# A change to a kernel

A Trainium2 kernel in raw Bass. Each change is traced through the code before it is run; then its result is given, and at the end why.

## The inputs

From the reference program:

~~~python
kernel_name = 'mk_sandwich_d1_jaxref_r4_b2c2d7'
_drawn_inputs = setup_inputs
def setup_inputs(seed: int=0):
    np.random.seed(seed)
    _w = jnp.asarray
    def _L0_attn_setup():
        import jax, jax.numpy as jnp
        import numpy as np
        import math
        B, T, D = (4, 1024, 512)
        H = 16
        HD = D // H
        L = 64
        K_TOP = 4
        key = jax.random.key(seed)
        ks = jax.random.split(key, 10)
        lim = 1.0 / math.sqrt(D)
        u = lambda k, shape: jax.random.uniform(k, shape, jnp.float32, -lim, lim)
        return {'hidden_states': jax.random.normal(ks[0], (B, T, D), jnp.float32), 'Wq': u(ks[1], (D, D)), 'bq': u(ks[2], (D,)), 'Wk': u(ks[3], (D, D)), 'bk': u(ks[4], (D,)), 'Wv': u(ks[5], (D, D)), 'bv': u(ks[6], (D,)), 'Wo': u(ks[7], (D, D)), 'bo': u(ks[8], (D,)), 'latent_keys': jax.random.normal(ks[9], (L, D), jnp.float32) * 0.1}
    _L0_attn_in = _L0_attn_setup()
    def _L0_ffn_setup():
        import jax, jax.numpy as jnp
        import numpy as np
        D_MODEL = 512
        D_EXPERT = 2048
        EPS = 1e-08
        def ternary_quant(w):
            scale = jnp.mean(jnp.abs(w)) + EPS
            q = jnp.clip(jnp.round(w / scale), -1.0, 1.0) * scale
            return w + jax.lax.stop_gradient(q - w)
        key = jax.random.key(seed)
        k_x, k_up, k_gate, k_down = jax.random.split(key, 4)
        std_in = 1.0 / np.sqrt(D_MODEL)
        std_exp = 1.0 / np.sqrt(D_EXPERT)
        return {'x': jax.random.normal(k_x, (4, 512, D_MODEL), dtype=jnp.float32), 'W_up': jax.random.normal(k_up, (D_EXPERT, D_MODEL), dtype=jnp.float32) * std_in, 'W_gate': jax.random.normal(k_gate, (D_EXPERT, D_MODEL), dtype=jnp.float32) * std_in, 'W_down': jax.random.normal(k_down, (D_MODEL, D_EXPERT), dtype=jnp.float32) * std_exp}
    _L0_ffn_in = _L0_ffn_setup()
    _d = {'L0_attn_hidden_states': _L0_attn_in['hidden_states'], 'L0_attn_Wq': _L0_attn_in['Wq'], 'L0_attn_bq': _L0_attn_in['bq'], 'L0_attn_Wk': _L0_attn_in['Wk'], 'L0_attn_bk': _L0_attn_in['bk'], 'L0_attn_Wv': _L0_attn_in['Wv'], 'L0_attn_bv': _L0_attn_in['bv'], 'L0_attn_Wo': _L0_attn_in['Wo'], 'L0_attn_bo': _L0_attn_in['bo'], 'L0_attn_latent_keys': _L0_attn_in['latent_keys'], 'L0_ffn_W_up': _L0_ffn_in['W_up'], 'L0_ffn_W_gate': _L0_ffn_in['W_gate'], 'L0_ffn_W_down': _L0_ffn_in['W_down']}
    _x0 = _d['L0_attn_hidden_states']
    _d['L0_attn_hidden_states'] = jax.random.normal(jax.random.fold_in(jax.random.key(seed), 1), (2, 2048, 512), dtype=_x0.dtype)
    del _x0
    return _d
def setup_inputs(seed=0):
    import zlib
    import numpy as np
    out = dict(_drawn_inputs(seed))
    spreads = {}
    factors = {'L0_attn_bq': 3.303}
    for name, (base, spread) in spreads.items():
        noise = np.random.default_rng([zlib.crc32(name.encode()), seed]).standard_normal(out[name].shape)
        drawn = base * np.exp(spread * noise) if base else spread * noise
        out[name] = jnp.asarray(drawn.astype(out[name].dtype))
    for name, factor in factors.items():
        out[name] = (out[name] * factor).astype(out[name].dtype)
    return out
~~~

## The kernel

This version passes the check below. Parts that the changes do not touch are left out, as marked.

~~~python
from contextlib import ExitStack
import concourse.bass as bass
from concourse import mybir
ALU = mybir.AluOpType
ACT = mybir.ActivationFunctionType
AX = mybir.AxisListType
F32 = mybir.dt.float32
F16 = mybir.dt.float16
U32 = mybir.dt.uint32
RMAX = bass.bass_isa.ReduceOp.max
RADD = bass.bass_isa.ReduceOp.add
P = 128
D = 512
KD = D // P
H = 16
HD = D // H
NL = 64
TOPK = 4
E = 2048
NE = E // P
TT = 4
CH = TT * P
PADS = 8 - TOPK
LW = NL + PADS
EPS = 1e-5
# ... lines 26 to 29 left out
WS = 2.0 ** 13
AS = 2.0 ** 5
PROJ = AS / (XS * WS)
# ... lines 33 to 69 stand in the diff
        def sb(name, shape, dt=F32):
            return ctx.enter_context(nc.sbuf_tensor(name, shape, dt))
        def sem(name):
            return ctx.enter_context(nc.semaphore(name))
        TU = sb("TU", [P, KD * E], F16)
        TG = sb("TG", [P, KD * E], F16)
        TD = sb("TD", [P, NE * D], F16)
        tu = TU[:, :].rearrange("p (k e) -> p k e", k=KD)
        tg = TG[:, :].rearrange("p (k e) -> p k e", k=KD)
        td = TD[:, :].rearrange("p (j d) -> p j d", j=NE)
        wT = [[sb(f"w{w}_{s}", [P, KD, D], F16) for s in ("hi", "lo")] for w in ("q", "v", "o")]
        latL = [sb(f"latL_{s}", [P, KD, 2 * NL], F16) for s in ("hi", "lo")]
        latV = [sb(f"latV_{s}", [P, H // 2, HD], F16) for s in ("hi", "lo")]
        bo_b = sb("bo_b", [P, D])
# ... lines 84 to 87 left out
        x1_kept = sb("x1_kept", [P, D])
        nby_kept = sb("nby_kept", [P, 1])
# ... lines 90 to 94 left out
        X1T = sb("X1T", [P, 2, KD, CH], F16)
# ... lines 96 to 109 left out
        mvf = sb("mvf", [P, 2, 2])
# ... lines 111 to 113 left out
        vaf = sb("vaf", [P, 2])
# ... lines 115 to 118 left out
        rcf = sb("rcf", [P, 2])
        nb1 = sb("nb1", [P, TT])
        nbx = sb("nbx", [P, 2])
        nby, nby_last = sb("nby", [P, TT]), sb("nby_last", [P, TT])
        nbf = sb("nbf", [P, 2])
# ... lines 124 to 142 left out
        tota = sb("tota", [P, 3])
        sw = sb("sw", [P, 3])
        hw = sb("hw", [P, 3])
# ... lines 146 to 151 stand in the diff
        def csem(name, n):
            PER[name] = n
            return sem(name)
        x_in_loaded = csem("x_in_loaded", 16)
        x_res_loaded = [sem(f"x_res_loaded{t}") for t in range(TT)]
        out_stored = [sem(f"out_stored{t}") for t in range(TT)]
        ln1_stats, ln1_mean, ln1_var, ln1_rstd, ln1_bias = (sem(f"ln1_{n}") for n in ("stats", "mean", "var", "rstd", "bias"))
        xn1_ready = sem("xn1_ready")
        x_hi, x_lo, x_t = sem("x_hi"), sem("x_lo"), [sem(f"x_t{s}") for s in range(2)]
        q_done, q32_ready, q_hi, q_lo = sem("q_done"), sem("q32_ready"), sem("q_hi"), sem("q_lo")
        v_read = sem("v_read")
        kept, nby_saved = sem("kept"), sem("nby_saved")
# ... lines 164 to 173 left out
        ln2_stats, ln2_mean, ln2_var, ln2_rstd, ln2_bias = (sem(f"ln2_{n}") for n in ("stats", "mean", "var", "rstd", "bias"))
        xn2_ready = sem("xn2_ready")
        x1_hi, x1_lo, x1_t = sem("x1_hi"), sem("x1_lo"), [sem(f"x1_t{s}") for s in range(2)]
        ug_done, tanh_ready, t1_ready, h32_ready = sem("ug_done"), sem("tanh_ready"), sem("t1_ready"), sem("h32_ready")
# ... lines 178 to 184 stand in the diff
        own_wait_pe = sem("own_wait_pe")
        aw_loaded = [sem(f"aw_loaded{n}") for n in range(7)]
        w_loaded = [sem(f"w_loaded{n}") for n in range(24)]
# ... lines 188 to 191 left out
        asum_done, tot_ready, tota_ready, tern_step = (sem(n) for n in ("asum_done", "tot_ready", "tota_ready", "tern_step"))
# ... lines 193 to 196 left out
        FREED = {"Q": (q32_ready, KD), "L": (l_ready, 8),
                 "DN": (f_sum, TT), "WT": (wt_lo, 3 * KD), "VW": (a32_ready, KD), "WO": (y_ready, TT)}
        def wait(eng, s, c, per, n):
            v = c * per + max(n, 0)
            if not isinstance(v, int) or v > 0:
                eng.wait_ge(s, v)
# ... lines 203 to 217 left out
        ASUM_DVE = (0, 1, 2, 3)
# ... lines 219 to 225 left out
        out_buf = [Lr[:, :, :].rearrange("p h l -> p (h l)")[:, D * s:D * s + D] for s in range(2)]
        def residual(is_last):
            return x_in if is_last else x1
        def split_buffers(kind, c, t):
            if kind == "first" and c == 0:
                return (qaT[t // 2][:, :, :].rearrange("p k t -> p (k t)").bitcast(F32)[:, (t % 2) * D:(t % 2 + 1) * D],
                        PT[:, 0, 2 * t:2 * t + 2, :].rearrange("p k t -> p (k t)"))
            if kind == "first" and c == 1:
                return xn[:, :], X1T[:, t // 2, 2 * (t % 2):2 * (t % 2) + 2, :].rearrange("p k t -> p (k t)")
            return xn[:, :], halves[:, t % 2, :]
# ... lines 236 to 249 left out
        WSCALE = (0, 2, 3)
        block = ctx.enter_context(nc.Block())
        @block.sync
        def _(sp):
# ... lines 254 to 271 left out
            sp.dma_start(raw_a[1].rearrange("p (m d) -> p m d", m=KD), Wv.rearrange("(m p) d -> p m d", p=P)).then_inc(aw_loaded[1], 16)
            sp.dma_start(raw_a[2].rearrange("p (m d) -> p m d", m=KD), Wo.rearrange("(m p) d -> p m d", p=P)).then_inc(aw_loaded[2], 16)
            load_ffn(1, Wg, *range(8))
            sp.dma_start(bo_b[:, :], bo.rearrange("(a d) -> a d", a=1).broadcast_to([P, D])).then_inc(aw_loaded[6], 16)
            def body(i, kind, att, ffn, nxt):
                def s1(t):
                    wait(sp, x_lo, i + 1, TT, t + 1)
                    sp.sem_inc(own_wait_sp, 1)
                    wait(sp, v_read, i, 1, 1)
                    sp.sem_inc(own_wait_sp, 1)
                    transpose_rows(XT, t, split_buffers(kind, 1, t)[1], x_t)
                def t2(c, t):
                    wait(sp, x1_lo, i + c, TT, t + 1)
                    sp.sem_inc(own_wait_sp, 1)
                    wait(sp, ug_done, i + c, NE, 0)
                    sp.sem_inc(own_wait_sp, 1)
                    if kind == "first" and t == 0:
                        for s in range(2):
                            sp.wait_ge(x_t[s], 64)
                    transpose_rows(X1T, t, halves[:, t % 2, :], x1_t)
                def pt(t):
                    wait(sp, p_lo, i, TT, t + 1)
                    sp.sem_inc(own_wait_sp, 1)
                    wait(sp, vw_done, i, KD, 0)
                    sp.sem_inc(own_wait_sp, 1)
                    sp.dma_start_transpose(PT[:, :, :, t * P:(t + 1) * P].rearrange("p s k t -> p (s k) t"),
                                           halves[:, :, :].rearrange("p s d -> p (s d)")).then_inc(p_t, 16)
                def out(t):
                    wait(sp, out_ready, i - 1, TT, t + 1)
                    sp.dma_start(chunk(ov, i - 1)[:, t, :], out_buf[t % 2]).then_inc(out_stored[t], 16)
                def reload(t):
# ... lines 303 to 309 stand in the diff
                    sp.wait_ge(tern_ready, q + 1)
                    sp.dma_start(stages[2][q], Wd.rearrange("(a p) (b e) -> a b p e", p=P, b=2)[q // 2, q % 2]).then_inc(w_loaded[16 + q], 16)
                if nxt:
                    wait(sp, xn1_ready, i, TT, TT)
                    sp.dma_start(x_in[:, :, :], chunk(xv, i + 1)).then_inc(x_in_loaded, 16)
                if kind == "first":
# ... lines 316 to 321 left out
                    sp.wait_ge(tp_done, 16)
                    for t in range(TT):
                        sp.dma_start(x1[:, t, :], xv[0, :, t, :]).then_inc(x_res_loaded[t], 16)
# ... lines 325 to 351 left out
        def _(pe):
            def body(i, kind, att, ffn, nxt):
                plan = plans[kind]
                j = i - 1
                def bank_of(what, c, n):
                    bank, before = plan[(what, c, n)]
# ... lines 358 to 362 left out
                def weights(w):
                    pe.wait_ge(aw_loaded[w], 16)
                    for m in range(KD):
                        bank = bank_of("WT", 0, KD * w + m)
# ... lines 367 to 395 left out
                def q(m):
                    bank = bank_of("Q", 0, m)
# ... lines 398 to 403 left out
                def logits(*tiles):
                    banks = {(t, b): ring[:, bank_of("L", 0, 2 * t + b), :].rearrange("p (a s q l) -> p a s q l", a=2, s=2, q=2)
                             for t in tiles for b in range(2)}
                    if kind == "first" and 0 in tiles:
                        pe.wait_ge(lat_lo, 1)
                    for g in range(KD):
                        if 0 in tiles:
                            wait(pe, q_lo, i, KD, g + 1)
                        for t in tiles:
                            for n, (a, c) in enumerate(((0, 0), (0, 1), (1, 0))):
                                for b in range(2):
                                    rows = slice(64 * b, 64 * b + 64)
                                    last = pe.matmul(banks[t, b][:, g // 2, :, g % 2, :], qaT[a][rows, g, t * P:(t + 1) * P],
                                                     latL[c][rows, g, :].rearrange("p (s l) -> p s l", s=2),
                                                     start=(n == 0), stop=(n == 2))
                                    if g == KD - 1 and n == 2:
                                        last.then_inc(l_done, 1)
                def v(m):
                    if m == 0 and kind == "first":
                        pe.wait_ge(wt_lo, 3 * KD)
                    last = project(1, bank_of("VW", 0, m), m, False)
                    if m == KD - 1:
                        last.then_inc(v_read, 1)
                def weigh(a):
# ... lines 428 to 433 left out
                    for n, (b, c) in enumerate(((0, 0), (0, 1), (1, 0))):
                        for r in range(4):
                            for s in range(2):
                                rows = slice(64 * s, 64 * s + 64)
                                last = pe.matmul(ring[32 * r:32 * r + 32, banks[s], :], latV[b][rows, 4 * a + r, :],
                                                 PT[rows, c, 4 * a + r, :], start=False, stop=(n == 2), skip_group_check=True)
                                if n == 2 and r == 3:
                                    last.then_inc(vw_done, 1)
                def wo(t):
                    bank = bank_of("WO", 0, t)
                    n = 0
                    for k in range(KD):
                        if t == 0:
                            wait(pe, a_lo, i, KD, k + 1)
                        for a, b in ((0, 0), (0, 1), (1, 0)):
                            n += 1
# ... lines 450 to 466 stand in the diff
                        if t == 0:
                            wait(pe, h_lo, j, NE, e + 1)
                        for a in range(2):
                            last = pe.matmul(ring[:, bank, :], hT[:, a, e, t * P:(t + 1) * P], td[:, e, :],
                                             start=(e == 0 and a == 0), stop=(e == NE - 1 and a == 1))
                    last.then_inc(dn_done, 1)
                if kind == "first":
# ... lines 474 to 476 left out
                if att:
                    for m in range(KD):
                        q(m)
                if kind == "first":
                    ternary(0)
                    ternary(1)
                if kind == "first":
                    logits(0, 1)
                    weights(1)
                    after = {3: [(weights, 2)], 5: [(logits, 2)], 8: [(logits, 3)], 15: [(v, 0)],
                             17: [(v, 1)], 19: [(v, 2)], 21: [(v, 3), (weigh, 0), (weigh, 1)],
                             23: [(wo, 0), (wo, 1), (wo, 2), (wo, 3)]}
                    for n in range(24):
                        if n >= 2:
                            ternary(n)
# ... lines 492 to 518 stand in the diff
            def body(i, kind, att, ffn, nxt):
                plan = plans[kind]
                j = i - 1
                def blocks(what, c, n):
                    return ring[:, plan[(what, c, n)][0], :].rearrange("p (k b) -> p k b", k=KD)
                def s1_rows(c, t):
                    wait(act, ln1_bias, i + c, 1, 1)
                    if kind == "first" and c == 0:
                        pass
                    elif t:
                        wait(act, x_lo, i + c, TT, t)
                    elif kind != "first":
                        wait(act, x1_lo, i - 1, TT, TT)
                    rows, half = split_buffers(kind, c, t)
                    act.activation(rows, x_in[:, t, :], ACT.Identity, scale=rs1[:, t:t + 1],
                                   bias=nb1[:, t:t + 1]).then_inc(xn1_ready, 1)
# ... lines 535 to 542 left out
                    act.activation(half[:, 0:D], rows, ACT.Copy).then_inc(x_hi, 1)
                def t2_rows(c, t):
                    wait(act, ln2_bias, i + c, TT, t + 1)
                    if t:
                        wait(act, x1_lo, i + c, TT, t)
                    elif nxt:
                        wait(act, x_lo, i + 1, TT, TT)
                    else:
                        wait(act, x1_lo, i - 1, TT, TT)
                    act.activation(xn[:, :], residual(kind == "last" and c == 0)[:, t, :], ACT.Identity, scale=rsx[:, t % 2:t % 2 + 1],
                                   bias=nbx[:, t % 2:t % 2 + 1]).then_inc(xn2_ready, 1)
                    wait(act, xn2_ready, i + c, TT, t + 1)
                    if t >= 2:
                        wait(act, x1_t[t % 2], i + c, 32, 16)
                    elif kind == "mid":
                        wait(act, x_t[t % 2], i + 1, 32, 32)
                    else:
                        wait(act, p_t, i, 16 * TT, 16 * TT)
                    act.activation(halves[:, t % 2, 0:D], xn[:, :], ACT.Copy).then_inc(x1_hi, 1)
                def weights_hi(w):
                    if w < 2:
                        act.wait_ge(scales, w + 1)
                    for m in range(KD):
                        act.wait_ge(wt_done, KD * w + m + 1)
                        act.activation(wT[w][0][:, :, m * P:(m + 1) * P], blocks("WT", 0, KD * w + m), ACT.Copy,
                                       scale=up[:, WSCALE[w]:WSCALE[w] + 1]).then_inc(wt_hi, 1)
                def latL_hi():
                    act.wait_ge(lat_done, 1)
                    act.wait_ge(zeroed, 1)
                    for hh in range(4):
                        rows = slice(HD * hh, HD * hh + HD)
                        last = act.activation(latL[0][rows, :, (hh % 2) * NL:(hh % 2 + 1) * NL],
                                              ug[rows, 0, 0:KD * NL].rearrange("p (g l) -> p g l", g=KD), ACT.Copy,
                                              scale=up[rows, 1:2])
                    last.then_inc(lat_hi, 1)
                def latV_hi():
                    for hh in range(2):
                        rows = slice(NL * hh, NL * hh + NL)
# ... lines 581 to 584 left out
                def abs_sum(*pieces):
                    for n in pieces:
                        act.wait_ge(w_loaded[n], 16)
                        before = n - len(ASUM_DVE)
# ... lines 589 to 606 left out
                def q(m):
# ... lines 608 to 612 left out
                    act.activation(p32[:, m % 2, :], ring[:, plan[("Q", 0, m)][0], :], ACT.Identity,
                                   scale=PROJ, bias=bqs[:, m:m + 1]).then_inc(q32_ready, 1)
# ... lines 615 to 617 left out
                def logits(*tiles):
                    for t in tiles:
                        for b in range(2):
                            wait(act, l_done, i, 8, 2 * t + b + 1)
                            if b == 0:
                                wait(act, p_ready, i, TT, t - 1)
                            act.activation(Lb[:, t % 2, :, :].rearrange("p (a b c) l -> p a b c l", a=2, b=2)[:, :, b, :, 0:NL],
                                           ring[:, plan[("L", 0, 2 * t + b)][0], :].rearrange("p (a c l) -> p a c l", a=2, c=4),
                                           ACT.Copy, scale=clo[:, 0:1]).then_inc(l_ready, 1)
# ... lines 627 to 632 left out
                def probs_hi(t):
# ... lines 634 to 636 left out
                    for s in range(2):
                        if t == 0 and ffn:
                            wait(act, x1_t[s], i - 1, 32, 32)
                    act.activation(halves[:, 0, :], Pb, ACT.Copy, scale=PS).then_inc(p_hi, 1)
                def vw(m):
# ... lines 642 to 646 left out
                    act.activation(p32[:, m % 2, :], ring[:, plan[("VW", 0, m)][0], :], ACT.Identity,
                                   scale=PROJ, bias=bvs[:, m:m + 1]).then_inc(a32_ready, 1)
# ... lines 649 to 651 left out
                def keep_residual():
                    wait(act, x1_ready, i, TT, 0)
                    wait(act, f_sum, j, TT, 0)
                    act.activation(x1_kept[:, :], x1[:, TT - 1, :], ACT.Copy).then_inc(kept, 1)
                def tanh(e):
                    wait(act, ug_done, j, NE, e + 1)
                    wait(act, h32_ready, j, NE, e - 1)
                    act.activation(ugt[:, e % 2, :], ug[:, 2 * (e % 2), :], ACT.Tanh, scale=cu[:, 0:1]).then_inc(tanh_ready, 1)
                def hidden_hi(e):
                    wait(act, h32_ready, j, NE, e + 1)
# ... lines 662 to 670 stand in the diff
                    weights_hi(0)
                    latL_hi()
                    abs_sum(4, 5, 6, 7)
# ... lines 674 to 679 stand in the diff
                    evict_ternary(1)
                    weights_hi(1)
                    after = {0: [(exp4, 0), (abs_sum, 8)], 1: [(exps, 0), (abs_sum, 9, 10)], 2: [(abs_sum, 11, 12)],
                             3: [(abs_sum, 13, 14)], 4: [(abs_sum, 15), (weights_hi, 2), (latV_hi,)], 5: [(probs_hi, 0), (exp4, 1)], 6: [(logits, 2), (exps, 1)],
# ... lines 684 to 690 stand in the diff
                        if n + 1 + AHEAD in BELOW_ACT:
                            sign(n + 1 + AHEAD)
                        for f, *a in after.get(n, ()):
                            f(*a)
                    return
                for e in range(NE):
                    if ffn:
                        tanh(e)
                        if e:
# ... lines 700 to 706 stand in the diff
                    if e in (3, 6, 11, 15):
                        exp4((3, 6, 11, 15).index(e))
                    if e in (5, 9, 13):
                        exps((5, 9, 13).index(e))
                    if e == 7:
                        probs_hi(0)
                        logits(2)
                    if e == 11:
                        probs_hi(1)
                        logits(3)
                    if e == 15:
                        probs_hi(2)
                if ffn:
                    hidden_hi(NE - 1)
                if att:
# ... lines 722 to 749 stand in the diff
            pool.memset(id32[:, :], 0.0).then_inc(id_zeroed, 1)
            pool.memset(nh[:, :], -0.5).then_inc(consts, 1)
            pool.wait_ge(id_zeroed, 1)
# ... lines 753 to 778 left out
            def body(i, kind, att, ffn, nxt):
                j = i - 1
                def low_q(m):
                    wait(pool, q_hi, i, KD, m + 1)
                    pool.tensor_tensor(qaT[1][:, m, :], p32[:, m % 2, :], qaT[0][:, m, :], ALU.subtract).then_inc(q_lo, 1)
                def low_a(m):
                    wait(pool, a_hi, i, KD, m + 1)
                    pool.tensor_tensor(qaT[1][:, m, :], p32[:, m % 2, :], qaT[0][:, m, :], ALU.subtract).then_inc(a_lo, 1)
                def shift(t):
                    wait(pool, replaced, i, TT, t + 1)
                    buf = Lb[:, t % 2, :, 0:NL]
                    pool.tensor_tensor(buf, buf, v8[:, t % 2, :, 0:1].broadcast_to([P, H, NL]), ALU.subtract).then_inc(shifted, 1)
                def normalise(t):
# ... lines 792 to 794 left out
                    pool.tensor_tensor(Pb.rearrange("p (h l) -> p h l", h=H), Lb[:, t % 2, :, 0:NL],
                                       r4[:, t % 2, :].rearrange("p (h a) -> p h a", a=1).broadcast_to([P, H, NL]),
                                       ALU.mult).then_inc(p_ready, 1)
                def hidden_lo(e):
                    wait(pool, h_hi, j, NE, e + 1)
                    pool.tensor_tensor(hT[:, 1, e, :], ugt[:, 2 + e % 2, :], hT[:, 0, e, :], ALU.subtract).then_inc(h_lo, 1)
                def rstd_y(t):
# ... lines 802 to 807 stand in the diff
                    all_sum(0)
                if att:
                    for m in range(KD):
                        low_q(m)
                        if kind == "first" and m == 2:
                            all_maxima(1)
                if kind == "first":
                    after = {0: [(shift, 0)], 3: [(normalise, 0)], 5: [(all_sum, 1), (shift, 1)], 7: [(normalise, 1)],
                             8: [(shift, 2)], 10: [(normalise, 2)], 12: [(shift, 3), (normalise, 3), (all_sum, 2), (ln1_rstd_of, i + 1)],
                             23: [(low_a, 0), (low_a, 1), (low_a, 2), (low_a, 3), (rstd_y, 0), (rstd_y, 1),
                                  (rstd_x, 0, 0), (rstd_x, 0, 1), (rstd_y, 2), (rstd_y, 3), (rstd_x, 0, 2), (rstd_x, 0, 3)]}
                    for n in range(24):
                        if n + 1 + AHEAD < 24:
                            below(n + 1 + AHEAD)
                        for f, *a in after.get(n, ()):
                            f(*a)
                    return
                for e in range(NE):
                    if ffn:
                        hidden_lo(e)
                    if not att:
                        continue
                    if e in (2, 6, 10, 14):
                        shift((2, 6, 10, 14).index(e))
                    if e in (4, 8, 12):
                        normalise((4, 8, 12).index(e))
                if nxt:
                    ln1_rstd_of(i + 1)
                if att:
# ... lines 837 to 848 stand in the diff
                    rstd_x(0, 0)
# ... lines 850 to 861 stand in the diff
            def maxima(src, s, v, col):
                dve.wait_ge(aw_loaded[s], v)
                dve.tensor_reduce(mx[:, col:col + 1], src, AX.X, ALU.max, apply_absolute_value=True).then_inc(mx_ready, 1)
            def powers(g):
                cols, one = slice(2 * g, 2 * g + 2), slice(g, g + 1)
                at = 6 * g
                dve.wait_ge(ma_ready, g + 1)
                dve.tensor_scalar(sc[:, cols], ma[:, cols], TINY, None, ALU.max).then_inc(sc_step, 1)
                dve.wait_ge(sc_step, at + 1)
                dve.tensor_scalar(sc[:, cols].bitcast(U32), sc[:, cols].bitcast(U32), 0x7F800000, None,
                                  ALU.bitwise_and).then_inc(sc_step, 1)
                dve.wait_ge(sc_step, at + 2)
                dve.reciprocal(inv[:, cols], sc[:, cols]).then_inc(sc_step, 1)
                dve.tensor_tensor(clo[:, one], sc[:, 2 * g:2 * g + 1], sc[:, 2 * g + 1:2 * g + 2], ALU.mult).then_inc(sc_step, 1)
                dve.wait_ge(sc_step, at + 4)
                dve.tensor_scalar(up[:, cols], inv[:, cols], WS, None, ALU.mult)
                dve.tensor_scalar(upb[:, one], inv[:, 2 * g:2 * g + 1], AS, None, ALU.mult).then_inc(sc_step, 1)
                dve.tensor_scalar(clo[:, one], clo[:, one], (float(HD) ** -0.5, 1.0)[g] / (AS * WS), None, ALU.mult).then_inc(sc_step, 1)
                dve.wait_ge(sc_step, at + 6)
                dve.tensor_scalar((bqs, bvs)[g][:, :], (bqc, bvc)[g][:, :], upb[:, one], None, ALU.mult).then_inc(scales, 1)
            def abs_sum(n):
                dve.wait_ge(w_loaded[n], 16)
                dve.tensor_reduce(asum[:, n:n + 1], stages[n // 8][n % 8], AX.X, ALU.add, apply_absolute_value=True).then_inc(own_asum, 1)
# ... lines 885 to 888 left out
            def tern_scale_of(w):
                dve.wait_ge(tota_ready, w + 1)
                dve.tensor_scalar(sw[:, w:w + 1], tota[:, w:w + 1], 1.0 / (E * D), QEPS, ALU.mult, ALU.add).then_inc(tern_step, 1)
                dve.wait_ge(tern_step, w + 1)
                dve.tensor_scalar(hw[:, w:w + 1], sw[:, w:w + 1], 0.5, None, ALU.mult)
                dve.tensor_scalar(nhw[:, w:w + 1], sw[:, w:w + 1], -0.5, None, ALU.mult).then_inc(tern_scale, 1)
                dve.wait_ge(tern_scale, w + 1)
            def ternarise(n):
# ... lines 897 to 901 left out
                elif n in BELOW_ACT:
# ... lines 903 to 905 left out
                dve.scalar_tensor_tensor(out=tern[n], in0=stages[w][q], scalar=hw[:, w:w + 1], in1=tern[n],
                                         op0=ALU.is_gt, op1=ALU.min if n in BELOW_ACT else ALU.subtract).then_inc(tern_ready, 1)
            def ffn_scales():
                dve.tensor_scalar(cu[:, :], sw[:, 0:1], 0.5 / XS, None, ALU.mult)
                dve.tensor_tensor(cf[:, 0:1], sw[:, 0:1], sw[:, 1:2], ALU.mult).then_inc(tern_step, 1)
                dve.wait_ge(tern_step, 4)
# ... lines 912 to 917 stand in the diff
                def blocks(what, c, n):
                    return ring[:, plan[(what, c, n)][0], :].rearrange("p (k b) -> p k b", k=KD)
                def ln1_stat(c):
# ... lines 921 to 930 left out
                    dve.tensor_scalar(va1[:, :], mv1[:, :, 1], XS ** -2, EPS * XS ** -2, ALU.mult, ALU.add).then_inc(ln1_var, 1)
                def ln1_biases(c):
                    wait(dve, ln1_rstd, i + c, 1, 1)
                    dve.scalar_tensor_tensor(out=nb1[:, :], in0=mv1[:, :, 0], scalar=-1.0, in1=rs1[:, :],
                                             op0=ALU.mult, op1=ALU.mult).then_inc(ln1_bias, 1)
                def s1_lo(c, t):
                    wait(dve, x_hi, i + c, TT, t + 1)
                    rows, half = split_buffers(kind, c, t)
                    dve.tensor_tensor(half[:, D:2 * D], rows, half[:, 0:D], ALU.subtract).then_inc(x_lo, 1)
                def weights_lo(w):
                    for m in range(KD):
                        dve.wait_ge(wt_hi, KD * w + m + 1)
                        dve.scalar_tensor_tensor(out=wT[w][1][:, :, m * P:(m + 1) * P], in0=blocks("WT", 0, KD * w + m),
                                                 scalar=up[:, WSCALE[w]:WSCALE[w] + 1],
                                                 in1=wT[w][0][:, :, m * P:(m + 1) * P],
                                                 op0=ALU.mult, op1=ALU.subtract).then_inc(wt_lo, 1)
                def keep_bias():
                    dve.tensor_copy(nby_kept[:, :], nby[:, TT - 1:TT]).then_inc(nby_saved, 1)
                def latL_lo():
                    dve.wait_ge(lat_hi, 1)
                    for hh in range(4):
                        rows = slice(HD * hh, HD * hh + HD)
# ... lines 953 to 957 left out
                def latV_lo():
                    dve.wait_ge(lat_hi, 2)
                    for hh in range(2):
                        rows = slice(NL * hh, NL * hh + NL)
# ... lines 962 to 992 left out
                def replace(t, b):
                    wait(dve, v8_ready, i, TT, t + 1)
                    wait(dve, p_raw, i, TT, t)
                    if ffn and t == 0 and b == 0:
                        for o in (2, 3):
                            wait(dve, out_stored[o], j, 16, 0)
# ... lines 999 to 1003 left out
                def sums(t):
                    wait(dve, e4_ready, i, TT, t + 1)
                    dve.tensor_reduce(s4[:, t % 2, :], d4[:, t % 2, :, :], AX.X, ALU.add).then_inc(sum_ready, 1)
# ... lines 1007 to 1009 left out
                def select(t):
                    wait(dve, e_ready, i, TT, t + 1)
                    buf = Lb[:, t % 2, :, 0:NL]
                    dve.scalar_tensor_tensor(out=buf, in0=Lr[:, :, 0:NL], scalar=HIT, in1=buf,
                                             op0=ALU.is_equal, op1=ALU.mult).then_inc(p_raw, 1)
                def probs_lo(t):
                    wait(dve, p_hi, i, TT, t + 1)
                    dve.scalar_tensor_tensor(out=halves[:, 1, :], in0=Pb, scalar=PS, in1=halves[:, 0, :],
                                             op0=ALU.mult, op1=ALU.subtract).then_inc(p_lo, 1)
                def f_a(t):
                    s = t % 2
                    wait(dve, dn_done, j, TT, t + 1)
                    dve.bn_stats(stf[:, s, :], ring[:, plan[("DN", -1, t)][0], :]).then_inc(f_stats, 1)
                    wait(dve, f_stats, j, TT, t + 1)
# ... lines 1024 to 1050 stand in the diff
                    if kind == "first" and t == 0:
                        dve.wait_ge(aw_loaded[6], 16)
                        dve.wait_ge(lat_lo, 2)
                    wait(dve, x1_ready, i, TT, t - 1)
                    dve.scalar_tensor_tensor(out=row[:, s, :], in0=ring[:, plan[("WO", 0, t)][0], :], scalar=clo[:, 1:2],
                                             in1=bo_b[:, :], op0=ALU.mult, op1=ALU.add).then_inc(y_ready, 1)
# ... lines 1057 to 1062 left out
                    dve.tensor_scalar(vay[:, s:s + 1], mvy[:, s, 1:2], EPS, None, ALU.add).then_inc(y_var, 1)
                def y_b(t):
# ... lines 1065 to 1071 left out
                    dve.scalar_tensor_tensor(out=buf, in0=row[:, s, :], scalar=rsy[:, s:s + 1], in1=buf, op0=ALU.mult, op1=ALU.add).then_inc(x1_ready, 1)
                    dve.tensor_scalar((nby_last if kind == "last" else nby)[:, t:t + 1], mvy[:, s, 0:1], rsy[:, s:s + 1], -1.0, ALU.mult, ALU.mult)
# ... lines 1074 to 1079 left out
                    dve.tensor_scalar(vax[:, s:s + 1], mvx[:, s, 1:2], XS ** -2, EPS * XS ** -2, ALU.mult, ALU.add).then_inc(ln2_var, 1)
# ... lines 1081 to 1151 left out
                for e in range(NE):
# ... lines 1153 to 1156 left out
                    if att:
                        for f, *a in AFTER[e]:
                            f(*a)
                if att:
                    probs_lo(2)
                if nxt:
                    ln1_stat(1)
                if att:
                    select(3)
                if nxt:
                    ln1_biases(1)
                if ffn:
                    f_a(0)
# ... lines 1170 to 1183 stand in the diff
                    y_b(0)
                    y_b(1)
                    y_c(0, 0)
# ... lines 1187 to 1189 left out
                    t2_lo(0, 0)
                    y_b(2)
                    t2_lo(0, 1)
# ... lines 1193 to 1204 stand in the diff
_INS = ["L0_attn_hidden_states", "L0_attn_Wq", "L0_attn_bq", "L0_attn_Wv", "L0_attn_bv", "L0_attn_Wo", "L0_attn_bo",
        "L0_attn_latent_keys", "L0_ffn_W_up", "L0_ffn_W_gate", "L0_ffn_W_down"]
def kernel(**inputs):
# ... lines 1208 to 1222 left out
~~~

## The check

Each version is built for the chip and then run in the instruction-level simulator with its race detector on. The run must end, and the outputs must be finite and agree with the reference within bounds. A version can fail by a data race, a semaphore race, a deadlock, NaN or inf, wrong values, a read of memory that it has not written, or a refusal by the build. The simulator fills memory that was never written with NaN and refuses most reads of bytes that still belong to an earlier tile.

## Change 1, to the kernel above

~~~diff
--- before.py
+++ after.py
@@ -33,37 +33,32 @@
 PS = 2.0 ** 11
 HS = 2.0 ** -26
 TINY = 2.0 ** -100
-def pe_order(kind):
-    att, ffn = kind != "tail", kind != "first"
-    o = []
+def ring_jobs(kind):
+    q = [("Q", 0, m) for m in range(KD)]
+    v = [("VW", 0, m) for m in range(KD)]
+    wo = [("WO", 0, t) for t in range(TT)]
+    lg = [("L", 0, n) for n in range(2 * TT)]
+    dn = [("DN", -1, t) for t in range(TT)]
+    wt = [("WT", 0, n) for n in range(3 * KD)]
     if kind == "first":
-        o += [("WT", 0, n) for n in range(KD)]
-    if att:
-        o += [("Q", 0, m) for m in range(KD)]
-        o += [("L", 0, n) for n in range(4)]
-        if kind == "first":
-            o += [("WT", 0, n) for n in range(KD, 3 * KD)]
-        o += [("L", 0, n) for n in range(4, 8)]
-    down = [("DN", -1, t) for t in range(TT)] if ffn else []
-    early = {"first": 0, "mid": 2, "last": 1, "tail": 4}[kind]
-    o += down[:early]
-    if att:
-        o += [("VW", 0, m) for m in range(KD)]
-        o += down[early:early + 1]
-        o += [("WO", 0, t) for t in range(TT)]
-        o += down[early + 1:]
-    return o
+        jobs = wt[:4] + q + lg[:4] + wt[4:] + lg[4:] + v + wo
+        return list(zip(jobs, [0, 1, 2, 3] * 7 + [1, 2, 3, 0]))
+    if kind == "mid":
+        jobs = q + lg + [v[0], v[1], dn[0], dn[1], v[2], v[3], dn[2]] + wo + [dn[3]]
+        return list(zip(jobs, [2, 3, 0, 1] + [2, 3, 0, 1] * 2 + [0, 1, 2, 3, 2, 3, 0, 1, 2, 3, 0, 1]))
+    if kind == "last":
+        jobs = q + lg + [v[0], v[1], dn[0], v[2], v[3], dn[1]] + wo + [dn[2], dn[3]]
+        return list(zip(jobs, [2, 3, 0, 1] + [2, 3, 0, 1] * 2 + [0, 1, 2, 3, 2, 0, 1, 3, 2, 0, 1, 3]))
+    return list(zip(dn, [2, 0, 1, 3]))
 def ring_plan(kind):
-    if kind == "first":
-        seq = pe_order(kind)
-        shift = -len(seq) % 4
-        return {job: ((n + shift) % 4, seq[n - 4] if n >= 4 else None) for n, job in enumerate(seq)}
-    if kind == "tail":
-        before = [(w, c - 1, n) for w, c, n in pe_order("last")[-4:]]
-    else:
-        before = [("WO", -1, 1), ("WO", -1, 2), ("WO", -1, 3), ("DN", -2, 3)]
-    seq = before + pe_order(kind)
-    return {seq[n]: (n % 4, seq[n - 4]) for n in range(4, len(seq))}
+    user, plan = {}, {}
+    if kind != "first":
+        for (w, c, n), bank in ring_jobs("last" if kind == "tail" else "mid"):
+            user[bank] = (w, c - 1, n)
+    for job, bank in ring_jobs(kind):
+        plan[job] = (bank, user.get(bank))
+        user[bank] = job
+    return plan
 def build(nc, x, Wq, bq, Wv, bv, Wo, bo, lat, Wu, Wg, Wd, out):
     NCH = x.shape[0] * x.shape[1] // CH
     with ExitStack() as ctx:
@@ -146,6 +141,7 @@
         nhw = sb("nhw", [P, 3])
         cu = sb("cu", [P, 1])
         cf = sb("cf", [P, 2])
+        cf2 = sb("cf2", [P, 1])
         ug = ctx.enter_context(nc.psum_tensor("ug", [P, 4, CH], F32))
         ring = ctx.enter_context(nc.psum_tensor("ring", [P, 4, CH], F32))
         PER = {}
@@ -178,7 +174,6 @@
         h_hi, h_lo = sem("h_hi"), sem("h_lo")
         dn_done = sem("dn_done")
         f_stats, f_mean, f_var, f_rstd, f_scale, f_bias, f_sum = (sem(f"f_{n}") for n in ("stats", "mean", "var", "rstd", "scale", "bias", "sum"))
-        f_varc = sem("f_varc")
         out_ready = sem("out_ready")
         own_wait = sem("own_wait")
         own_wait_sp = sem("own_wait_sp")
@@ -303,7 +298,7 @@
                     if t == TT - 1:
                         wait(sp, kept, i - 1, 1, 1)
                     else:
-                        wait(sp, f_sum, i - 1, TT, t + 1)
+                        wait(sp, out_ready, i - 1, TT, t + 1)
                     sp.sem_inc(own_wait_sp, 1)
                     sp.dma_start(x1[:, t, :], chunk(xv, i)[:, t, :]).then_inc(x_res_loaded[t], 16)
                 def down_piece(q):
@@ -450,17 +445,20 @@
                             last = pe.matmul(ring[:, bank, :], qaT[a][:, k, t * P:(t + 1) * P], wT[2][b][:, k, :],
                                              start=(n == 1), stop=(n == 3 * KD))
                     last.then_inc(wo_done, 1)
-                def upgate(e):
-                    if e == 0:
+                def upgate(e, half=None):
+                    cols = slice(0, CH) if half is None else slice(half * 2 * P, half * 2 * P + 2 * P)
+                    if e == 0 and half is not None:
                         for s in range(2):
-                            wait(pe, x1_t[s], j, 32, 32)
-                    wait(pe, h32_ready, j, NE, e - 1)
+                            wait(pe, x1_t[s], j, 32, 16 * half + 16)
+                    if not half:
+                        wait(pe, h32_ready, j, NE, e - 1)
                     for s, w in ((0, tu), (1, tg)):
                         for k in range(KD):
                             for b in range(2):
-                                last = pe.matmul(ug[:, 2 * (e % 2) + s, :], w[:, k, e * P:(e + 1) * P], X1T[:, b, k, :],
+                                last = pe.matmul(ug[:, 2 * (e % 2) + s, cols], w[:, k, e * P:(e + 1) * P], X1T[:, b, k, cols],
                                                  start=(k == 0 and b == 0), stop=(k == KD - 1 and b == 1))
-                    last.then_inc(ug_done, 1)
+                    if half != 0:
+                        last.then_inc(ug_done, 1)
                 def down(t):
                     bank = bank_of("DN", -1, t)
                     for e in range(NE):
@@ -492,27 +490,36 @@
                         for f, *a in after.get(n, ()):
                             f(*a)
                     return
-                for e in range(NE):
+                for half in range(2):
+                    upgate(0, half)
+                    upgate(1, half)
+                for e in range(2, NE):
+                    if att and e == 2:
+                        logits(0, 1)
                     upgate(e)
-                    if att and e == 0:
-                        logits(0, 1)
                     if att and e == 6:
                         logits(2)
                     if att and e == 10:
                         logits(3)
-                early = {"mid": 2, "last": 1, "tail": 4}[kind]
-                for t in range(early):
-                    down(t)
-                if att:
-                    for m in range(KD):
-                        v(m)
+                if att:
+                    v(0)
+                    v(1)
+                    down(0)
+                    if kind == "mid":
+                        down(1)
+                    v(2)
+                    v(3)
                     weigh(0)
                     weigh(1)
-                    down(early)
+                    down(2 if kind == "mid" else 1)
                     for t in range(TT):
                         wo(t)
-                for t in range(early + 1, TT):
-                    down(t)
+                    if kind == "last":
+                        down(2)
+                    down(3)
+                else:
+                    for t in range(TT):
+                        down(t)
             bodies(pe, body)
         @block.scalar
         def _(act):
@@ -662,9 +669,11 @@
                     if e == 0:
                         wait(act, dn_done, j, TT, 0)
                     act.activation(hT[:, 0, e, :], ugt[:, 2 + e % 2, :], ACT.Copy).then_inc(h_hi, 1)
-                def out_rows(t):
-                    wait(act, f_sum, j, TT, t + 1)
-                    act.activation(out_buf[t % 2], out_buf[t % 2], ACT.Identity, bias=nbf[:, t % 2:t % 2 + 1]).then_inc(out_ready, 1)
+                def f_rows(t):
+                    wait(act, f_bias, j, TT, t + 1)
+                    wait(act, out_stored[(t + 2) % 4], j, 16, 16 if t >= 2 else 0)
+                    act.activation(out_buf[t % 2], ring[:, plan[("DN", -1, t)][0], :], ACT.Identity, scale=rcf[:, t % 2:t % 2 + 1],
+                                   bias=nbf[:, t % 2:t % 2 + 1]).then_inc(f_sum, 1)
                 if kind == "first":
                     for t in range(TT):
                         s1_rows(0, t)
@@ -674,6 +683,8 @@
                 if att:
                     for m in range(KD):
                         q(m)
+                        if ffn and m < 2:
+                            t2_rows(-1, 2 + m)
                 if kind == "first":
                     logits(0, 1)
                     evict_ternary(0)
@@ -684,7 +695,7 @@
                              7: [(abs_sum, 16, 17)], 8: [(exp4, 2), (abs_sum, 18, 19)], 9: [(probs_hi, 1), (logits, 3), (exps, 2), (abs_sum, 20)],
                              10: [(abs_sum, 21, 22)], 11: [(exp4, 3), (abs_sum, 23)], 12: [(probs_hi, 2), (exps, 3)],
                              13: [(probs_hi, 3)], 17: [(s1_rows, 1, 0)], 19: [(s1_rows, 1, 1)], 21: [(s1_rows, 1, 2)],
-                             22: [(vw, 0), (vw, 1), (vw, 2), (vw, 3)], 23: [(s1_rows, 1, 3)], 24: [(t2_rows, 0, 0), (t2_rows, 0, 1), (t2_rows, 0, 2), (t2_rows, 0, 3)]}
+                             22: [(vw, 0), (vw, 1), (vw, 2), (vw, 3)], 23: [(s1_rows, 1, 3)], 24: [(t2_rows, 0, 0), (t2_rows, 0, 1)]}
                     for n in range(25):
                         if n > 2:
                             evict_ternary(n - 1)
@@ -700,7 +711,7 @@
                             hidden_hi(e - 1)
                     if not att:
                         continue
-                    if e == 0:
+                    if e == 1:
                         logits(0, 1)
                     if e == 1 and nxt:
                         keep_residual()
@@ -722,28 +733,30 @@
                     exps(3)
                     probs_hi(3)
                 if ffn:
-                    out_rows(0)
+                    f_rows(0)
                 if nxt:
                     s1_rows(1, 0)
                     s1_rows(1, 1)
-                if ffn and kind != "last":
-                    out_rows(1)
+                    f_rows(1)
                 if att:
                     for m in range(KD):
                         vw(m)
-                if kind == "last":
-                    out_rows(1)
                 if nxt:
                     s1_rows(1, 2)
                     s1_rows(1, 3)
-                    out_rows(2)
-                if att:
-                    for t in range(TT):
-                        t2_rows(0, t)
+                    f_rows(2)
+                else:
+                    f_rows(1)
+                if att:
+                    t2_rows(0, 0)
+                    t2_rows(0, 1)
+                if kind == "last":
+                    t2_rows(0, 2)
+                    t2_rows(0, 3)
                 if not nxt:
-                    out_rows(2)
-                if ffn:
-                    out_rows(3)
+                    f_rows(2)
+                if ffn and not nxt:
+                    f_rows(3)
             bodies(act, body)
         @block.gpsimd
         def _(pool):
@@ -802,6 +815,18 @@
                     rstd(rsy[:, t % 2:t % 2 + 1], vay[:, t % 2:t % 2 + 1], 1, y_var, i, TT, t + 1, y_rstd)
                 def rstd_x(c, t):
                     rstd(rsx[:, t % 2:t % 2 + 1], vax[:, t % 2:t % 2 + 1], 1, ln2_var, i + c, TT, t + 1, ln2_rstd)
+                def f_out(t):
+                    wait(pool, f_sum, j, TT, t + 1)
+                    pool.tensor_tensor(out_buf[t % 2], out_buf[t % 2], residual(kind == "tail")[:, t, :],
+                                       ALU.add).then_inc(out_ready, 1)
+                def f_shift(t):
+                    wait(pool, f_sum, j, TT, t + 1)
+                    pool.tensor_tensor(out_buf[t % 2], out_buf[t % 2], nbf[:, t % 2:t % 2 + 1].broadcast_to([P, D]),
+                                       ALU.add).then_inc(out_ready, 1)
+                def s1_lo(c, t):
+                    wait(pool, x_hi, i + c, TT, t + 1)
+                    rows, half = split_buffers(kind, c, t)
+                    pool.tensor_tensor(half[:, D:2 * D], rows, half[:, 0:D], ALU.subtract).then_inc(x_lo, 1)
                 def rstd_f(t):
                     rstd(rsf[:, t % 2:t % 2 + 1], vaf[:, t % 2:t % 2 + 1], 1, f_var, j, TT, t + 1, f_rstd)
                 if kind == "first":
@@ -837,12 +862,22 @@
                     normalise(3)
                 if ffn:
                     rstd_f(0)
+                    f_out(0)
+                if nxt:
+                    s1_lo(1, 0)
+                    s1_lo(1, 1)
                     rstd_f(1)
+                    f_out(1)
                 if att:
                     for m in range(KD):
                         low_a(m)
                 if nxt:
+                    s1_lo(1, 2)
+                    s1_lo(1, 3)
                     rstd_f(2)
+                elif ffn:
+                    rstd_f(1)
+                    f_out(1)
                 if att:
                     rstd_y(0)
                     rstd_y(1)
@@ -850,12 +885,20 @@
                     rstd_x(0, 1)
                     rstd_y(2)
                     rstd_y(3)
+                if nxt:
+                    f_out(2)
+                if att:
                     rstd_x(0, 2)
                     rstd_x(0, 3)
                 if not nxt:
                     rstd_f(2)
+                    f_out(2)
                 if ffn:
                     rstd_f(3)
+                if ffn and nxt:
+                    f_shift(3)
+                elif ffn:
+                    f_out(3)
             bodies(pool, body)
         @block.vector
         def _(dve):
@@ -912,6 +955,8 @@
                 dve.scalar_tensor_tensor(out=cf[:, 1:2], in0=cf[:, 0:1], scalar=0.5 / (XS * XS * HS), in1=sw[:, 2:3],
                                          op0=ALU.mult, op1=ALU.mult).then_inc(tern_step, 1)
                 dve.wait_ge(tern_step, 5)
+                dve.tensor_tensor(cf2[:, :], cf[:, 1:2], cf[:, 1:2], ALU.mult).then_inc(tern_step, 1)
+                dve.wait_ge(tern_step, 6)
             def body(i, kind, att, ffn, nxt):
                 plan = plans[kind]
                 j = i - 1
@@ -1024,27 +1069,26 @@
                     dve.sem_inc(own_wait, 1)
                     dve.bn_aggr(mvf[:, s, :], stf[:, s, :]).then_inc(f_mean, 1)
                     wait(dve, f_mean, j, TT, t + 1)
-                    dve.tensor_scalar(vaf[:, s:s + 1], mvf[:, s, 1:2], cf[:, 1:2], cf[:, 1:2], ALU.mult, ALU.mult).then_inc(f_varc, 1)
-                    wait(dve, f_varc, j, TT, t + 1)
-                    dve.tensor_scalar(vaf[:, s:s + 1], vaf[:, s:s + 1], EPS, None, ALU.add).then_inc(f_var, 1)
-                def keeps(t):
-                    return kind == "mid" and t == TT - 1
+                    dve.tensor_scalar(vaf[:, s:s + 1], mvf[:, s, 1:2], cf2[:, :], EPS, ALU.mult, ALU.add).then_inc(f_var, 1)
                 def f_b(t):
                     s = t % 2
-                    if keeps(t):
-                        wait(dve, kept, j, 1, 1)
-                        wait(dve, nby_saved, j, 1, 1)
                     wait(dve, f_rstd, j, TT, t + 1)
-                    wait(dve, out_ready, j, TT, t - 1)
+                    wait(dve, f_sum, j, TT, t - 1)
                     dve.tensor_tensor(rcf[:, s:s + 1], rsf[:, s:s + 1], cf[:, 1:2], ALU.mult).then_inc(f_scale, 1)
                     wait(dve, f_scale, j, TT, t + 1)
+                    if kind == "mid" and t == TT - 1:
+                        shift = nby_kept[:, :]
+                    else:
+                        shift = (nby_last if kind == "tail" else nby)[:, t:t + 1]
                     dve.scalar_tensor_tensor(out=nbf[:, s:s + 1], in0=mvf[:, s, 0:1], scalar=rcf[:, s:s + 1],
-                                             in1=(nby_last[:, t:t + 1] if kind == "tail" else nby_kept[:, :] if keeps(t) else nby[:, t:t + 1]),
-                                             op0=ALU.mult, op1=ALU.subtract, reverse1=True).then_inc(f_bias, 1)
-                    wait(dve, out_stored[(t + 2) % 4], j, 16, 16 if t >= 2 else 0)
+                                             in1=shift, op0=ALU.mult, op1=ALU.subtract, reverse1=True).then_inc(f_bias, 1)
+                def f_row(t):
+                    s = t % 2
+                    wait(dve, f_sum, j, TT, t)
+                    wait(dve, kept, j, 1, 1)
+                    wait(dve, out_stored[(t + 2) % 4], j, 16, 16)
                     dve.scalar_tensor_tensor(out=out_buf[s], in0=ring[:, plan[("DN", -1, t)][0], :], scalar=rcf[:, s:s + 1],
-                                             in1=x1_kept[:, :] if keeps(t) else residual(kind == "tail")[:, t, :],
-                                             op0=ALU.mult, op1=ALU.add).then_inc(f_sum, 1)
+                                             in1=x1_kept[:, :], op0=ALU.mult, op1=ALU.add).then_inc(f_sum, 1)
                 def y_a(t):
                     s = t % 2
                     wait(dve, wo_done, i, TT, t + 1)
@@ -1170,14 +1214,14 @@
                     f_b(0)
                 if att:
                     probs_lo(3)
-                if ffn:
+                if nxt:
                     f_a(1)
                     f_b(1)
-                if nxt:
-                    for t in range(TT):
-                        s1_lo(1, t)
                     f_a(2)
                     f_b(2)
+                elif ffn:
+                    f_a(1)
+                    f_b(1)
                 if att:
                     y_a(0)
                     y_a(1)
@@ -1193,12 +1237,18 @@
                     y_b(3)
                     y_c(0, 2)
                     y_c(0, 3)
+                if ffn and nxt:
+                    f_a(3)
+                if att:
                     t2_lo(0, 2)
+                if ffn and nxt:
+                    f_b(3)
+                    f_row(3)
+                if att:
                     t2_lo(0, 3)
                 if not nxt:
                     f_a(2)
                     f_b(2)
-                if ffn:
                     f_a(3)
                     f_b(3)
             bodies(dve, body)
~~~

### Trace

1. The hunks, in order.
- `ring_plan` now takes explicit banks from `ring_jobs`.
- `cf2` is added and `f_varc` removed. `reload` waits `out_ready` instead of `f_sum`.
- PE: `upgate` gains column halves of `ug` and `X1T`. `logits(0, 1)` moves to before `upgate(2)`, and `down` and `v` are reordered.
- ACT: `f_rows` replaces `out_rows`. `t2_rows` for rows 2 and 3 moves into the next body, and `logits(0, 1)` moves to e==1.
- Pool: `f_out`, `f_shift` and `s1_lo` are added.
- DVE: `cf2`, a one-step `vaf`, a shorter `f_b`, a new `f_row`, and a reordered tail.

2. Bank lists. The first body has 4+4+4+8+4+4+4 = 32 jobs, and 28+4 banks. Mid: Q 2,3,0,1; L 2,3,0,1 twice; V0 0, V1 1, DN0 2, DN1 3, V2 2, V3 3, DN2 0, WO 1,2,3,0, DN3 1. The PE order v0 v1 down0 down1 v2 v3 weigh down2 wo down3 matches. Last: V0 0, V1 1, DN0 2, V2 3, V3 2, DN1 0, WO 1,3,2,0, DN2 1, DN3 3, which also matches. No other job enters a V bank between `v` and `weigh`.

3. Does the steady-state predecessor fit body 1? Q3 there names `("DN", -2, 3)`, whose value is -4+4 = 0, so nothing is waited for. The real previous user of bank 1 is WO0 of the first body. Q0 on bank 2 already waits for WO1, meaning `y_ready` of 2, and the count passes 1 on the way. Closed. Tail: dn0 bank 2 after WO2, dn1 bank 0 after WO3, dn2 bank 1 after DN2, dn3 bank 3 after DN3. Correct.

4. Half `upgate`. Half 0 waits for `x1_t[s]` at 32j+16, rows 0 and 1, and reads columns 0:256. Half 1 waits for 32j+32. Does the second `start=True` in a bank destroy half 0? The Trainium skill's PSUM page says the flag clears written bits over the whole bank, not data. Half 0's group has finished, so its data stays. `if half != 0` increments `ug_done` once per e. The `h32_ready` wait stands on half 0, ahead of half 1 in PE order.

5. Deferred `t2_rows(-1, 2)` in body i+1. It waits for `ln2_bias` 4i+3, `x1_lo` 4i+2 and `x1_t[0]` 32i+16, and reads `x1` since c is not 0. Could `x1` row 2 be reloaded first? `reload(2)` waits `out_ready` for row 2 of that chunk, which needs ACT's later `f_rows(2)`. Row 3 waits `kept`, issued at e==1, also after on ACT. `probs_hi(0)` still waits for both `x1_t` at 32, so `halves` is safe.

6. Is there a cycle across the boundary? DVE ends body i with `f_a(3)`, `t2_lo(0, 2)`, `f_b(3)`, `f_row(3)`, `t2_lo(0, 3)`. `t2_lo(0, 2)` needs ACT's `q(0)` and then `t2_rows(-1, 2)` of the next body. PE's `q(0)` uses bank 2, freed by WO1, before these. PE's `q(3)` waits for `f_row(3)`, which needs only `t2_rows(-1, 2)`. Pool's `low_q` follows `f_shift(3)`, which needs `f_row(3)`. ACT reaches row 2 after `q(0)` alone. The inner waits of ACT's `q` are left out. No cycle is visible.

7. Mid body middle. Pool: `f_out(0)`, `s1_lo(1, 0)`, `s1_lo(1, 1)`, `rstd_f(1)`, `f_out(1)`, `low_a`, `s1_lo(1, 2)`, `s1_lo(1, 3)`, `rstd_f(2)`. ACT: `f_rows(0)`, two `s1_rows`, `f_rows(1)`, `vw`, two `s1_rows`, `f_rows(2)`. PE's v2 waits `f_sum` 1 and v3 waits 2; both come before ACT's `vw`. `v_read` then releases the transposes that `s1_rows(1, 2)` needs. DN2 on bank 0 needs `a32_ready` 1, from `vw(0)`. This advances.

8. `y_b(2)` needs `reload(2)`, so it needs `f_out(2)`, which sits after `rstd_y(3)` on Pool. That needs `y_a(3)`. The printed DVE calls put `y_b(2)` after three hidden lines, and no later place has `y_a(2)`, `y_a(3)` or `y_c(0, 1)`. These must therefore lie before `y_b(2)`, so this is not a cycle. The placement of `reload` in the sync body is left out.

9. ACT's `logits(0, 1)` at e==1 follows `hidden_hi(0)`, which needs `h32_ready` 1. A DVE consumer of `l_ready` in `AFTER[0]` ahead of hidden row 0 would stall, but that table is left out. PE issues these logits after both halves of e=0 and 1, and `tanh(1)` needs only `ug_done` 2. The printed lines show no cycle.

10. `out_buf`. `f_rows(0)` overwrites `Lr` from ACT. Its last DVE reader, `select(3)`, precedes `f_b(0)`, whose `f_bias` ACT waits for. `f_rows(2)` waits `out_stored[0]`, `f_row(3)` waits `out_stored[1]`, both at 16(j+1). The next `replace` waits for stores 2 and 3.

11. `nbf` and `rcf` slots. `f_b(t)` waits `f_sum` t-1, so the ACT reader two rows back is done. But `f_shift(3)` on Pool reads `nbf[:, 1]` after `f_sum`. The next writer is `f_b(1)` of the next body, which waits `f_rstd` from `rstd_f(1)`. That is issued on Pool after `f_shift(3)`, and each Q7 core takes its share in order, so that completion lies behind the read.

12. Removed waits. `nby_saved` guarded a same-engine read of `nby_kept`. The Trainium skill's VectorE page warns that such a read needs a semaphore. DVE waits on increments of its own later instructions, for example `wait(dve, f_stats, ...)` and `f_scale`, before that read, so the copy has retired. `kept` moved to `f_row`, the only reader of `x1_kept`; its count in body i is j+1 = i, matching. `keep_residual` still waits `f_sum` 4j, which covers the previous `f_row`.

13. `nby` itself: `f_b(0..2)` precede `y_b` in mid. Row 3 uses `nby_kept`; last writes `nby_last` while reading `nby`. Correct.

14. Semaphore producers. `f_sum` has three ACT increments and one DVE; `f_row` waits for 3, and the next `f_rows(0)` waits for a later `f_bias`. `x_lo` switches from DVE to Pool between bodies, chained through `x_hi`. Single-valued.

15. Arithmetic and legality. `vaf = var*cf2 + EPS` equals the old two steps. `cf2` is written after `tern_step` 5 and awaited at 6. Row output is ring·rcf + nbf + residual in either order. Pool touches only SBUF; PSUM is read by ACT and DVE, separated by `f_bias`. In the last body, DN1 waits for `vw(0)`, which precedes `f_rows(1)`.

16. Weighing. No printed line yields a fault. The riskiest new access is the deferred read of `x1` rows 2 and 3, closed by `wait(sp, out_ready, i - 1, TT, t + 1)` and `kept`. The residual risk is a deadlock through the hidden sync order or `AFTER`. The forecast is a pass.

Verdict before the run: it passes the check (chance of passing: 77 in 100).

### Result

The version passed the check.

## Why change 1 passed

A near version deadlocked:

~~~text
DeadlockException: Deadlock detected!
simulate(): machine quiescent with 32 timeline(s) still parked — deadlock:
  core 0 I-1701: parked on SemWait { wait: SyncWait { sync_type: semaphore, id: 176, ant_name: Some("f_sum"), wait_mode: sem_ge_reg, wait_value: None, wait_reg: Some("PE_tmp_1023") }, receive_overhead_ns: 29 }
  core 0 I-3702: parked on SemWait { wait: SyncWait { sync_type: semaphore, id: 116, ant_name: Some("x_lo"), wait_mode: sem_ge_reg, wait_value: None, wait_reg: Some("Activation_tmp_3693") }, receive_overhead_ns: 8 }
[cut]
~~~

From that version to this one (the hunks that bear on the fault; 2 others are left out):

~~~diff
--- before.py
+++ after.py
@@ -756,5 +756,5 @@
                 if not nxt:
                     f_rows(2)
-                if ffn:
+                if ffn and not nxt:
                     f_rows(3)
             bodies(act, body)
@@ -864,8 +865,8 @@
                     f_out(0)
                 if nxt:
+                    s1_lo(1, 0)
+                    s1_lo(1, 1)
                     rstd_f(1)
                     f_out(1)
-                    s1_lo(1, 0)
-                    s1_lo(1, 1)
                 if att:
                     for m in range(KD):
@@ -1079,4 +1083,11 @@
                     dve.scalar_tensor_tensor(out=nbf[:, s:s + 1], in0=mvf[:, s, 0:1], scalar=rcf[:, s:s + 1],
                                              in1=shift, op0=ALU.mult, op1=ALU.subtract, reverse1=True).then_inc(f_bias, 1)
+                def f_row(t):
+                    s = t % 2
+                    wait(dve, f_sum, j, TT, t)
+                    wait(dve, kept, j, 1, 1)
+                    wait(dve, out_stored[(t + 2) % 4], j, 16, 16)
+                    dve.scalar_tensor_tensor(out=out_buf[s], in0=ring[:, plan[("DN", -1, t)][0], :], scalar=rcf[:, s:s + 1],
+                                             in1=x1_kept[:, :], op0=ALU.mult, op1=ALU.add).then_inc(f_sum, 1)
                 def y_a(t):
                     s = t % 2
@@ -1227,10 +1238,11 @@
                     y_c(0, 2)
                     y_c(0, 3)
-                if nxt:
+                if ffn and nxt:
                     f_a(3)
                 if att:
                     t2_lo(0, 2)
-                if nxt:
+                if ffn and nxt:
                     f_b(3)
+                    f_row(3)
                 if att:
                     t2_lo(0, 3)
~~~

The riskiest place is the mid body's three-engine chain. ACT runs `f_rows(0)`, `s1_rows(1, 0)`, `s1_rows(1, 1)`, `f_rows(1)`. The second row stops at `wait(act, x_lo, i + c, TT, t)` until row 0's low half exists. This change makes Pool produce that half, and Pool issues `s1_lo(1, 0)` before `rstd_f(1)` and `f_out(1)`, so it needs nothing that ACT still holds back.

The near version put `f_out(1)` first. It waits for `f_sum` 4j+2, which only `f_rows(1)` gives, and that stands on ACT behind the `x_lo` wait: a closed cycle. The message shows ACT parked on `x_lo` and PE on `f_sum`, likely `v(3)`, whose bank 3 follows DN1. The rule comes from the code: each engine issues its list in order.

The near version likely held a second cycle, not run to. ACT's `f_rows(3)` needed `f_b(3)`, which DVE issues after `t2_lo(0, 2)`. That needs `t2_rows(-1, 2)`, which ACT reaches only after `f_rows(3)`. The wait inside `t2_lo` is left out. Here `if ffn and not nxt:` drops that ACT call, and DVE's own `f_row(3)` replaces it. A cycle of waits like the first would hang a chip too.

The trace in hindsight. The forecast was right. Step 7 decided it: it lists Pool's `s1_lo` calls before `f_out(1)`, though it never names the `x_lo` wait that makes this order necessary. Step 6 covers the second chain.

Step 6, "needs only `t2_rows(-1, 2)`": `f_row(3)` also waits for `f_sum` 4j+3, `kept` and `out_stored[1]`, and `f_b(3)` before it for `f_rstd`. Step 14, "three ACT increments and one DVE": true for mid bodies; the last and tail bodies have four from ACT.

Steps 6, 8 and 9 rested on left-out lines. The pass settles, for the simulator, the doubts about `AFTER` and the sync order.

To carry over. When a producer such as `s1_lo` moves to another engine, write out both engines' lists and check that nothing ahead of it there waits on work queued behind its consumer.
